# A change to a kernel

A Trainium2 kernel in raw Bass. Each change is traced through the code before it is run; then its result is given, and at the end why.

## The inputs

The reference program's inputs, by name, type and shape:

~~~text
x: float32 [16, 56, 256]
ctx_1024: float32 [16, 1500, 128]
mask_BxS2_bf1: bool [16, 1500]
L0_xattn_Wq: float32 [256, 2048]
L0_xattn_Wk: float32 [128, 1024]
L0_xattn_Wv: float32 [128, 1024]
L0_xattn_Wo: float32 [2048, 256]
L0_ffn_factors: float32 [8, 256, 256]
L0_ffn_bias: float32 [256]
L1_xattn_Wq: float32 [256, 2048]
L1_xattn_Wk: float32 [128, 2048]
L1_xattn_Wv: float32 [128, 2048]
L1_xattn_Wo: float32 [2048, 256]
L1_xattn_gq: float32 [128]
L1_xattn_gk: float32 [128]
L1_ffn_w_router: float32 [256, 16]
L1_ffn_we1: float32 [16, 256, 128]
L1_ffn_we3: float32 [16, 256, 128]
L1_ffn_we2: float32 [16, 128, 256]
L1_ffn_ws1: float32 [256, 512]
L1_ffn_ws3: float32 [256, 512]
L1_ffn_ws2: float32 [512, 256]
~~~

## The kernel

This version passes the check below. Parts that the changes do not touch are left out, as marked.

~~~python
from collections import namedtuple
from contextlib import ExitStack
import concourse.bass as bass
# ... lines 4 to 9 stand in the diff
AX = mybir.AxisListType
B, QS, D = 16, 56, 256
S, C = 1500, 128
H, HD, G0 = 16, 128, 8
KT, NT = 125, 12
QW, HALF = H * QS, H * QS // 2
TT, NTT = 112, 8
KC = D // 128
RANK, E, HS = 8, 16, 512
NEXP = E + HS // 128
# ... lines 20 to 26 stand in the diff
NG = 4
DVE_G = 3
STEPS = ["MMMMMA"] * 3 + ["MMMNNA"] * 3 + ["NNNNNA"] * 2 + ["TNNNNNA"] + ["NNNNNA"] * 3
SIDE = "".join(STEPS)
NSIDE = len(SIDE)
STEP_AT = [sum(len(x) for x in STEPS[:t]) for t in range(NT + 1)]
SIDE_V = sum(x != "A" for x in SIDE)
SIDE_A = SIDE.count("A")
assert (SIDE.count("M"), SIDE.count("N"), SIDE_A) == (QBLK * NMC, NT * DVE_G, NT) and NSIDE % 2 == 1
def need(eng, sem, value):
    if isinstance(value, int) and value <= 0:
        return
    eng.wait_ge(sem, value)
def side_number(k):
    return SIDE[:k].count(SIDE[k])
def side_done(s, batch, k):
    if SIDE[k] == "A":
        return s.side_act, SIDE_A * batch + SIDE[:k + 1].count("A")
    return s.side_dve, SIDE_V * batch + sum(x != "A" for x in SIDE[:k + 1])
def layer_norm_vector(dve, m, s):
# ... lines 47 to 52 left out
    dve.tensor_scalar(m.vareps[:, :], m.meanvar[:, :, 1], LN_EPS, None, ALU.add).then_inc(s.ln_var, 1)
    dve.wait_ge(s.ln_std, 1)
    dve.reciprocal(m.rstd[:, :], m.std[:, :]).then_inc(s.ln_rstd, 1)
    dve.wait_ge(s.ln_rstd, 1)
    for j in range(NTT):
        dve.tensor_scalar(m.xn[:, j, :], m.x[:, j, :], m.meanvar[:, j, 0:1], m.rstd[:, j:j + 1],
                          ALU.subtract, ALU.mult).then_inc(s.xn, 1)
# ... lines 60 to 63 left out
def semaphores(sem, tag, names):
    return namedtuple("Semaphores", names)(*[sem(f"{tag}_{n}") for n in names])
class Buffers:
    pass
class Banks:
    def __init__(self, jobs, sems, count=8):
        self.jobs, self.sems, self.count = jobs, sems, count
    def number(self, n):
        return sum(j[0] == self.jobs[n][0] for j in self.jobs[:n + 1])
    def wait_free(self, pe, n):
        if n >= self.count:
            pe.wait_ge(self.sems[self.jobs[n - self.count][0]], self.number(n - self.count))
def before_attention(nc, m, a, tag, sem):
    s = semaphores(sem, tag, LN_SEMAPHORES + ["ld_x", "ld_mask", "ld_const", "ld_w0", "ld_w1", "const", "ready", "on_act", "on_dve", "xnT",
                 "fold", "w_hi", "g_hi", "mcount"])
    jobs = [("act", "fold", i) for i in range(8)]
# ... lines 80 to 84 left out
    with ExitStack() as ctx:
        sb = lambda n, sh, dt: ctx.enter_context(nc.sbuf_tensor(f"{tag}_{n}", sh, dt))
# ... lines 87 to 97 left out
        def _(sp):
            sp.dma_start(wqT[:, :, :], a.wqT0).then_inc(s.ld_w0, 16)
            sp.dma_start(wkT0[:, :, :], a.wkT0).then_inc(s.ld_w0, 16)
            sp.dma_start(m.x[:, :, :], a.x).then_inc(s.ld_x, 16)
            sp.dma_start(wkT1[:, :, :], a.wkT1).then_inc(s.ld_w1, 16)
            sp.dma_start(wk1[:, :], a.wk1).then_inc(s.ld_w1, 16)
# ... lines 104 to 109 stand in the diff
            act.wait_ge(s.ld_w1, 32)
            act.activation(m.norm_hi[:, DVE_G * 512:], wk1[:, :], ACT.Copy).then_inc(s.w_hi, 1)
            for n, (who, kind, i) in enumerate(jobs):
                bank = bk[n % 8]
                if kind == "fold":
                    act.wait_ge(s.ready, n + 1)
                    act.activation(fold[:, 2 * i:2 * i + 2, :, :], bank[:, :], ACT.Copy, scale=SCALE).then_inc(s.on_act, 1)
                elif kind == "gram":
                    act.wait_ge(s.ready, n + 1)
                    act.activation(m.norm_hi[:, 512 * i:512 * i + 512], bank[:, :], ACT.Copy).then_inc(s.g_hi, 1)
                elif kind == "turn":
                    act.wait_ge(s.ready, n + 1)
                    act.activation(m.xnT[:, i // 2, HALF * (i % 2):HALF * (i % 2) + HALF], bank[:, 0:HALF],
                                   ACT.Copy).then_inc(s.on_act, 1)
                elif who == "act":
                    act.wait_ge(s.ready, n + 1)
                    h, half = i // 2, i % 2
                    act.activation(m.qs[:, 8 * half:8 * half + 8, h, :],
                                   bank[:, 0:HALF].rearrange("p (b q) -> p b q", q=QS), ACT.Copy).then_inc(s.on_act, 1)
        @block.vector
        def _(dve):
            dve.memset(m.ones[:, :], 1.0).then_inc(s.const, 1)
            dve.memset(m.ones8[:, :].bitcast(F32), 1.0).then_inc(s.const, 1)
            dve.memset(m.eps[:, :], RMS_EPS).then_inc(s.const, 1)
            dve.wait_ge(s.ld_x, 16)
            layer_norm_vector(dve, m, s)
            dve.wait_ge(s.ld_mask, 16)
            dve.tensor_scalar(m.mask_bias[:, :, :], masku[:, :, :], MASKED, -MASKED, ALU.mult, ALU.add).then_inc(s.const, 1)
            dve.tensor_copy(maskf[:, :, :], masku[:, :, :]).then_inc(s.mcount, 1)
            dve.wait_ge(s.mcount, 1)
            dve.tensor_reduce(msum[:, :], maskf[:, :, :], AX.X, ALU.add).then_inc(s.mcount, 1)
# ... lines 141 to 143 left out
            for n, (who, kind, i) in enumerate(jobs):
# ... lines 145 to 148 left out
                if kind == "gram":
                    dve.wait_ge(s.g_hi, i + 1)
                    cols = slice(512 * i, 512 * i + 512)
                    dve.tensor_tensor(m.norm_lo[:, cols], bank[:, :], m.norm_hi[:, cols].bitcast(F32),
                                      ALU.subtract).then_inc(s.on_dve, 1)
                elif kind == "valid":
                    dve.tensor_scalar(m.valid[:, :], bank[:, 0:B], 1.0, None, ALU.min).then_inc(s.on_dve, 1)
                else:
                    h, half = i // 2, i % 2
                    dve.tensor_copy(m.qs[:, 8 * half:8 * half + 8, h, :],
                                    bank[:, 0:HALF].rearrange("p (b q) -> p b q", q=QS)).then_inc(s.on_dve, 1)
        @block.tensor
        def _(pe):
            for n, (who, kind, i) in enumerate(jobs):
# ... lines 163 to 176 left out
                        last = pe.matmul(bank[:, 128 * c:128 * c + 128], wkT1[:, h, :], wkT1[:, h, :],
                                         start=True, stop=True)
                elif kind == "valid":
                    pe.wait_ge(s.mcount, 2)
                    pe.wait_ge(s.const, 1)
# ... lines 182 to 188 stand in the diff
                        last = pe.transpose(bank[:, TT * c:TT * c + TT], m.xn[:, j, 128 * (i // 2):128 * (i // 2) + 128],
                                            m.ident[0:TT, 0:TT])
                else:
                    if i == 0:
                        pe.wait_ge(s.on_act, 12)
                    h, half = i // 2, i % 2
                    for kc in range(KC):
                        last = pe.matmul(bank[:, 0:HALF], fold[:, h, kc, :], m.xnT[:, kc, HALF * half:HALF * half + HALF],
# ... lines 197 to 225 stand in the diff
            msq = sb("msq", [KT, NT, 12], F32)
            msqa = sb("msqa", [KT, NT, 4], F32)
# ... lines 228 to 238 stand in the diff
            with eng.Fori(1, B // 2 - 1) as i:
                body(2 * i, 0, True, True)
# ... lines 241 to 256 stand in the diff
            def body(b, par, nxt, nxt2):
                if nxt:
                    load_nat(b + 1, 1 - par)
                if nxt2:
                    load_land(b + 2)
                    if first:
# ... lines 263 to 272 left out
        def _(act):
            def high_parts(b, par):
                act.wait_ge(s.ld_land, 16 * (b + 1))
                need(act, s.scores, NT * (b - 1))
                act.activation(chi[par][:, :], land[:, :], ACT.Copy).then_inc(s.ctx_hi, 1)
# ... lines 278 to 286 stand in the diff
                if t == 0:
                    need(act, s.rk_pre, 2 * b)
                bank = side[(k + par) % 2]
                for c in range(4):
                    sq = bank[0:KT, 128 * c:128 * c + 128]
                    last = act.activation(sq, sq, ACT.Square, accum_out=msqa[:, t, c:c + 1])
                last.then_inc(s.side_act, 1)
            def exp(b, par, t):
                if first:
                    act.wait_ge(s.scores, NT * b + t + 1)
                    src = slots[0:KT, slot_of(par, t), :, 0:HALF]
# ... lines 298 to 311 stand in the diff
                if first:
                    act.activation(dst, psO[:, :, 0:HALF], ACT.Copy, scale=m.valid[:, bass.ds(b, 1)]).then_inc(s.o_raw, 1)
                else:
# ... lines 315 to 353 stand in the diff
                    q, v = side_done(s, b - 1, SIDE.rindex("M"))
# ... lines 355 to 377 stand in the diff
                mask_row(1)
            batches(pool, body)
        @block.vector
        def _(dve):
            def max_chunk(b, par, k):
                i = side_number(k)
                j, c = i // NMC, i % NMC
                dve.wait_ge(s.side_pe, NSIDE * b + k + 1)
                if i == 0:
                    dve.wait_ge(s.mask_row, b + 1)
                    need(dve, s.negmax, b)
                bank = side[(k + par) % 2][0:TT, 0:MC]
                dve.sem_inc(s.dve_passed, 1)
                dve.tensor_tensor_reduce(bank, bank, mrow[:, MC * c:MC * c + MC], 1.0, -3.0e38, ALU.add, ALU.max,
                                         mx[:, j, c:c + 1]).then_inc(s.side_dve, 1)
                if i == QBLK * NMC - 1:
                    q, v = side_done(s, b, k)
                    dve.wait_ge(q, v)
                    dve.tensor_reduce(negmax[:, :], mx[:, :, :], AX.X, ALU.max, negate=True).then_inc(s.negmax, 1)
            def spread_shift(b, par, k):
                dve.wait_ge(s.side_pe, NSIDE * b + k + 1)
                need(dve, s.scores, NT * (b - 1))
                src = side[(k + par) % 2][0:QBLK, 0:TT].unsqueeze(1).to_broadcast([QBLK, QBLK, TT])
                dve.tensor_tensor(shift[par][:, :].rearrange("p (j c) -> p j c", c=TT), src,
                                  m.diag[:, :].rearrange("p (j c) -> p j c", c=TT), ALU.mult).then_inc(s.side_dve, 1)
            def norms(b, par, k):
# ... lines 404 to 412 stand in the diff
                dve.wait_ge(s.side_pe, NSIDE * b + k + 1)
# ... lines 414 to 420 stand in the diff
                {"M": max_chunk, "N": norms, "T": spread_shift}[SIDE[k]](b, par, k)
            def norms_out(b):
                dve.wait_ge(s.side_dve, SIDE_V * (b + 1))
                dve.wait_ge(s.side_act, SIDE_A * (b + 1))
                dst = m.rk[:, bass.ds(b, 1), :, :].rearrange("p o t h -> p (o t) h")
                dve.tensor_scalar(dst[:, :, 0:12], msq[:, :, :], 1.0 / HD, RMS_EPS, ALU.mult, ALU.add).then_inc(s.rk_pre, 1)
                dve.tensor_scalar(dst[:, :, 12:16], msqa[:, :, :], 1.0 / HD, RMS_EPS, ALU.mult, ALU.add).then_inc(s.rk_pre, 1)
            def scale_scores(b, par, t):
                dve.wait_ge(s.scores, NT * b + t + 1)
                need(dve, s.probs, NT * b + t - 1)
                src = slots[0:KT, slot_of(par, t), :, 0:HALF].rearrange("p a (h q) -> p a h q", q=QS)
# ... lines 432 to 509 stand in the diff
                if k == 0:
                    pe.wait_ge(s.ctx_hi, b + 1)
                    pe.wait_ge(s.q_hi, b + 1)
                if k >= 2:
                    pe.wait_ge(*side_done(s, b, k - 2))
                elif not (isinstance(b, int) and b == 0):
                    pe.wait_ge(*side_done(s, b - 1, k - 2 + NSIDE))
                if kind == "M":
                    j, c = i // NMC, i % NMC
                    last = pe.matmul(bank[0:TT, 0:MC], qhi[par][:, TT * j:TT * j + TT], chi[par][:, MC * c:MC * c + MC],
                                     start=True, stop=True)
                elif kind == "T":
                    pe.wait_ge(s.negmax, b + 1)
                    last = pe.transpose(bank[0:QBLK, 0:TT], negmax[:, :], m.ident[0:TT, 0:TT])
                else:
                    t, g = (i // DVE_G, i % DVE_G) if kind == "N" else (i, DVE_G)
                    keys, cols = slice(KT * t, KT * t + KT), slice(512 * g, 512 * g + 512)
                    if kind == "A":
                        if t == 0:
                            pe.wait_ge(s.ctx_lo, b + 1)
                        pe.matmul(bank[0:KT, :], clo[par][:, keys], m.norm_hi[:, cols], start=True, stop=False)
                    pe.matmul(bank[0:KT, :], chi[par][:, keys], m.norm_lo[:, cols], start=kind == "N", stop=False)
# ... lines 532 to 558 stand in the diff
    jobs += [("dve", "out", i) for i in range(4)]
    jobs += [("act", "turn", i) for i in range(4)]
    jobs += [("dve", "ffn", j) for j in range(NTT)]
    jobs += [("act", "turn2", i) for i in range(4)]
    banks = Banks(jobs, {"act": s.on_act, "dve": s.on_dve})
    with ExitStack() as ctx:
        sb = lambda n, sh, dt: ctx.enter_context(nc.sbuf_tensor(f"{tag}_{n}", sh, dt))
# ... lines 566 to 570 left out
        fac = sb("fac", [128, KC, RANK, D], F32)
# ... lines 572 to 577 left out
        sq = [sb(f"sq{i}", [HD, HALF], F32) for i in range(2)]
        std = [sb(f"std{i}", [HD, HALF], F32) for i in range(2)]
        qn = [sb(f"qn{i}", [HD, HALF], F32) for i in range(2)]
        block = ctx.enter_context(nc.Block())
        NQ = 2 * H
        first_q = len(jobs)
# ... lines 584 to 589 stand in the diff
            sp.dma_start(wq[:, :, :], a.wq1).then_inc(s.ld_wq, 16)
            sp.dma_start(wkT[:, :, :], a.wkT1).then_inc(s.ld_wk, 16)
            sp.dma_start(gains[:, :], a.gains).then_inc(s.ld_g, 16)
        @block.scalar
        def _(act):
            for n, (who, kind, i) in enumerate(jobs):
# ... lines 596 to 603 left out
                act.wait_ge(s.ready, n + 1)
                if kind == "vo":
                    act.activation(vo[:, 2 * i:2 * i + 2, :], bank[:, :], ACT.Copy).then_inc(s.on_act, 1)
                elif kind == "outT":
                    act.activation(yT[:, i // 2, HALF * (i % 2):HALF * (i % 2) + HALF], bank[:, 0:HALF],
                                   ACT.Copy).then_inc(s.on_act, 1)
                else:
                    act.activation(m.xnT[:, i // 2, HALF * (i % 2):HALF * (i % 2) + HALF], bank[:, 0:HALF],
                                   ACT.Copy).then_inc(s.on_act, 1)
            for n in range(NQ + 3):
                if n < NQ:
                    act.wait_ge(s.q, n + 1)
                    need(act, s.ms, n - 1)
                    act.activation(sq[n % 2][:, :], bk[n % 4][:, 0:HALF], ACT.Square).then_inc(s.sq, 1)
                if 1 <= n <= NQ:
                    act.wait_ge(s.ms, n)
                    need(act, s.rinv, n - 2)
                    act.activation(std[(n - 1) % 2][:, :], bk[4 + (n - 1) % 2][:, 0:HALF], ACT.Sqrt, bias=m.eps[:, 0:1],
                                   scale=1.0 / HD).then_inc(s.std, 1)
                if n >= 3:
                    k = n - 3
                    act.wait_ge(s.qf, k + 1)
                    act.activation(m.qs[:, 8 * (k % 2):8 * (k % 2) + 8, k // 2, :],
# ... lines 627 to 632 stand in the diff
            dve.tensor_scalar(gain[:, :], gains[:, 0:1], gains[:, 1:2], SCALE, ALU.mult, ALU.mult).then_inc(s.gain, 1)
            for n, (who, kind, i) in enumerate(jobs):
                bank = bk[n % 8]
                if kind == "turn" and i == 0:
                    dve.wait_ge(s.on_dve, 4)
                    layer_norm_vector(dve, m, s1)
                    dve.wait_ge(s.ld_bias, 16)
                    dve.wait_ge(s1.xn, NTT)
                    dve.tensor_tensor(m.x[:, :, :], m.x[:, :, :], bias[:, :].unsqueeze(1).to_broadcast([TT, NTT, D]),
                                      ALU.add).then_inc(s.bias, 1)
                    dve.wait_ge(s.rk_std, 1)
                    dve.reciprocal(m.rk[:, :, :, :], m.rk[:, :, :, :]).then_inc(s.rk_inv, 1)
                if kind == "turn2" and i == 0:
                    dve.wait_ge(s.on_dve, 4 + NTT)
# ... lines 647 to 649 left out
                dve.wait_ge(s.ready, n + 1)
                if kind == "out":
                    dve.tensor_tensor(m.x[:, 2 * i:2 * i + 2, :], bank[0:TT, :].rearrange("p (j d) -> p j d", d=D),
                                      m.x[:, 2 * i:2 * i + 2, :], ALU.add).then_inc(s.on_dve, 1)
                else:
                    if i == 0:
                        dve.wait_ge(s.bias, 1)
                    dve.scalar_tensor_tensor(m.x[:, i, :], bank[0:TT, 0:D], float(RANK) ** -0.5, m.x[:, i, :],
                                             ALU.mult, ALU.add).then_inc(s.on_dve, 1)
            dve.wait_ge(s.gain, 1)
            for n in range(NQ):
                dve.wait_ge(s.std, n + 1)
                need(dve, s.qf, n - 1)
                dve.reciprocal(qn[n % 2][:, :], std[n % 2][:, :]).then_inc(s.rinv, 1)
# ... lines 664 to 725 left out
def after_attention(nc, m, a, out, tag, sem):
    s = semaphores(sem, tag, LN_SEMAPHORES + ["ld_wv", "ld_wo", "ld_r", "ready", "on_act", "on_dve", "logit", "exp", "rt", "cw", "st",
                 "ld_e0", "ld_e1", "h1", "h3", "silu", "hid", "y", "add", "cwe", "st_out"])
    jobs = [("act", "vo", i) for i in range(8)]
# ... lines 730 to 734 left out
    with ExitStack() as ctx:
        sb = lambda n, sh, dt: ctx.enter_context(nc.sbuf_tensor(f"{tag}_{n}", sh, dt))
# ... lines 737 to 864 left out
        def _(pe):
            for n, (who, kind, i) in enumerate(jobs):
# ... lines 867 to 900 left out
                last.then_inc(s.ready, 1)
            pe.wait_ge(s.logit, 2)
            def body(e, par):
# ... lines 904 to 916 left out
                for j in range(NTT):
# ... lines 918 to 920 left out
                    last = pe.matmul(bk[4 + j // 2][0:TT, D * (j % 2):D * (j % 2) + D], hid[par][:, TT * j:TT * j + TT],
                                     w[:, 512:512 + D], start=True, stop=True)
                    if j % 2 == 1:
                        last.then_inc(s.y, 1)
            experts(pe, body)
def build(nc, a, out):
    with ExitStack() as ctx:
# ... lines 928 to 954 stand in the diff
def kernel(**inputs):
    import numpy as np
    import concourse.bacc as bacc
    from concourse import mybir as _mybir
    from concourse.bass_utils import run_bass_kernel_spmd as run
# ... lines 960 to 969 left out
    arrays = {
        "x": c(i["x"].reshape(8, 112, 256).transpose(1, 0, 2)),
        "ctxT": c(ctx.transpose(2, 0, 1)),
        "ctxN": c(ctx.reshape(16, 12, 125, 128).transpose(0, 2, 1, 3)),
        "mask": c(mask),
# ... lines 975 to 980 stand in the diff
        "factors": c(i["L0_ffn_factors"].reshape(8, 2, 128, 256).transpose(2, 1, 0, 3)),
        "bias": i["L0_ffn_bias"].reshape(1, 256),
        "wq1": chunks(i["L1_xattn_Wq"]), "wkT1": heads(i["L1_xattn_Wk"], 16), "wvT1": heads(i["L1_xattn_Wv"], 16),
        "wk1": c(i["L1_xattn_Wk"][:, 1536:]),
# ... lines 985 to 997 left out
~~~

## The check

Each version is built for the chip and then run in the instruction-level simulator with its race detector on. The run must end, and the outputs must be finite and agree with the reference within bounds. A version can fail by a data race, a semaphore race, a deadlock, NaN or inf, wrong values, a read of memory that it has not written, or a refusal by the build. The simulator fills memory that was never written with NaN and refuses most reads of bytes that still belong to an earlier tile.

## Change 1, to the kernel above

~~~diff
--- before.py
+++ after.py
@@ -4,6 +4,7 @@
 from concourse import mybir
 F32 = mybir.dt.float32
 F32R = mybir.dt.float32r
+BF16 = mybir.dt.bfloat16
 U8 = mybir.dt.uint8
 ALU = mybir.AluOpType
 ACT = mybir.ActivationFunctionType
@@ -20,7 +21,7 @@
 TOPK = 4
 LN_EPS = 1e-5
 RMS_EPS = 1e-5
-MASKED = 30000.0
+MASKED = 32768.0
 SCALE = float(HD) ** -0.5
 MC, NMC = 500, 3
 QBLK = 8
@@ -104,6 +105,8 @@
             sp.dma_start(masku[:, :, :], a.mask_cols).then_inc(s.ld_mask, 16)
             sp.dma_start(m.ident[:, :], a.ident).then_inc(s.ld_const, 16)
             sp.dma_start(m.diag[:, :], a.diag).then_inc(s.ld_const, 16)
+            sp.dma_start(m.row_of[:, :, :], a.row_of).then_inc(s.ld_const, 16)
+            sp.dma_start(m.pick[:, :, :], a.pick).then_inc(s.ld_const, 16)
         @block.scalar
         def _(act):
             layer_norm_scalar(act, m, s)
@@ -182,7 +185,7 @@
                     last = pe.matmul(bank[:, 0:B], m.ones[0:KT, :], msum[:, :], start=True, stop=True)
                 elif kind == "turn":
                     if i == 0:
-                        pe.wait_ge(s.ld_const, 32)
+                        pe.wait_ge(s.ld_const, 64)
                         pe.wait_ge(s.xn, NTT)
                     for c in range(4):
                         j = 4 * (i % 2) + c
@@ -197,29 +200,33 @@
                                          start=kc == 0, stop=kc == KC - 1)
                 last.then_inc(s.ready, 1)
 def attention(nc, m, a, tag, sem, first):
-    names = ["ld_land", "ld_nat0", "ld_nat1", "ld_mask", "ctx_hi", "ctx_lo", "q_hi", "q_lo", "nat_hi", "xq", "mask_row",
-             "scores", "scaled", "probs", "pv", "acc", "den", "inv", "o_raw", "o_done", "side_pe", "side_dve",
-             "side_act", "negmax", "shift", "rk_pre", "dve_passed", "pool_passed"]
-    s = semaphores(sem, tag, names)
-    ld_nat = [s.ld_nat0, s.ld_nat1]
+    s = semaphores(sem, tag, [
+        "ld_land", "ld_nat", "ld_mask", "ctx_hi", "ctx_lo", "q_hi", "q_lo", "nat_hi", "nat_lo", "xq", "mask_row",
+        "scores", "scaled", "probs", "p_hi", "p_lo0", "p_lo1", "pv", "acc", "den", "inv", "spread", "o_raw", "o_done",
+        "side_pe", "side_dve", "side_act", "negmax", "rk_pre", "dve_passed", "pool_passed"])
     consumed = s.probs if first else s.scaled
+    LAG = 1 if first else 2
+    NP = 2 if first else 3
+    POOL_LO = NT // 2 if first else 0
     with ExitStack() as ctx:
         sb = lambda n, sh, dt: ctx.enter_context(nc.sbuf_tensor(f"{tag}_{n}", sh, dt))
         psum = lambda n, sh: ctx.enter_context(nc.psum_tensor(f"{tag}_{n}", sh, F32))
         land = sb("land", [C, S], F32)
         chi = [sb(f"chi{i}", [C, S], F32R) for i in range(2)]
         clo = [sb(f"clo{i}", [C, S], F32R) for i in range(2)]
-        nat = [sb(f"nat{i}", [KT, NT, C], F32) for i in range(2)]
+        nat = sb("nat", [KT, NT, C], F32)
+        nhi = [sb(f"nhi{i}", [KT, NT, C], F32R) for i in range(2)]
+        nlo = [sb(f"nlo{i}", [KT, NT, C], F32R) for i in range(2)]
         qhi = [sb(f"qhi{i}", [C, QW], F32R) for i in range(2)]
         qlo = [sb(f"qlo{i}", [C, QW], F32R) for i in range(2)]
-        P = [sb(f"probs{i}", [KT, QW], F32) for i in range(3)]
-        acc = [sb(f"acc{i}", [KT, QW], F32) for i in range(2)]
-        inv = sb("inv", [128, QW], F32)
+        P = [sb(f"probs{i}", [KT, QW], F32) for i in range(NP)]
+        phi = [sb(f"phi{i}", [KT, QW], F32R) for i in range(NP)]
+        plo = [sb(f"plo{i}", [KT, QW], F32R) for i in range(NP)]
+        acc = sb("acc", [KT, QW], F32)
+        inv = sb("inv", [QBLK, TT], F32)
         if first:
-            nathi = sb("nathi", [KT, NT, C], F32R)
-            xq = sb("xq", [KT, NT, C], F32)
             masku = sb("masku", [TT, S], U8)
-            mrow = sb("mrow", [TT, S], F32)
+            mrow = sb("mrow", [TT, S], BF16)
             mx = sb("mx", [TT, QBLK, NMC], F32)
             negmax = sb("negmax", [TT, QBLK], F32)
             shift = [sb(f"shift{i}", [QBLK, QW], F32R) for i in range(2)]
@@ -228,11 +235,19 @@
             side = [psum(f"side{i}", [128, 512]) for i in range(2)]
         else:
             scaled = [sb(f"scaled{i}", [KT, QW], F32) for i in range(2)]
+            norm_banks = psum("norm", [128, 2, 512])
         slots = psum("slots", [128, 2, 2, 512])
         psO = psum("psO", [128, 2, 512])
         block = ctx.enter_context(nc.Block())
         def slot_of(par, t):
-            return par if t == 0 else (par + 1 + t) % 2
+            return (par, 1 - par)[t] if first and t < 2 else (par + 1 + t) % 2 if first else t % 2
+        def norm_slot(par):
+            return slots[:, par, :, :] if first else norm_banks[:, :, :]
+        def low_done(eng, b, t):
+            if POOL_LO:
+                eng.wait_ge((s.p_lo0, s.p_lo1)[t % 2], POOL_LO * b + t // 2 + 1)
+            else:
+                eng.wait_ge(s.p_lo1, NT * b + t + 1)
         def batches(eng, body):
             body(0, 0, True, True)
             body(1, 1, True, True)
@@ -241,16 +256,21 @@
                 body(2 * i + 1, 1, True, True)
             body(B - 2, 0, True, False)
             body(B - 1, 1, False, False)
+        def ahead(b, par, t, nxt):
+            if t + LAG < NT:
+                return [(b, par, t + LAG)]
+            return [(b + 1, 1 - par, t + LAG - NT)] if nxt else []
         @block.sync
         def _(sp):
             def load_land(b):
                 need(sp, s.ctx_lo, b)
                 sp.dma_start(land[:, :], a.ctxT[:, bass.ds(b, 1), :]).then_inc(s.ld_land, 16)
             def load_nat(b, par):
-                need(sp, s.pv, NT * (b - 1))
                 if first:
-                    need(sp, s.xq, b - 1)
-                sp.dma_start(nat[par][:, :, :], a.ctxN[bass.ds(b, 1), :, :, :]).then_inc(ld_nat[par], 16)
+                    need(sp, s.side_dve, SIDE_V * b)
+                else:
+                    need(sp, s.nat_lo, b)
+                sp.dma_start(nat[:, :, :], a.ctxN[bass.ds(b, 1), :, :, :]).then_inc(s.ld_nat, 16)
             def load_mask(b):
                 need(sp, s.mask_row, b)
                 sp.dma_start(masku[:, :], a.mask[bass.ds(b, 1), :].to_broadcast([TT, S])).then_inc(s.ld_mask, 16)
@@ -278,9 +298,9 @@
                 act.activation(qhi[par][:, :], m.qs[:, bass.ds(b, 1), :, :].rearrange("p o h q -> p (o h q)"),
                                ACT.Copy).then_inc(s.q_hi, 1)
             def nat_high(b, par):
-                act.wait_ge(ld_nat[par], 16 * (b // 2 + 1))
-                need(act, s.xq, b)
-                act.activation(nathi[:, :, :], nat[par][:, :, :], ACT.Copy).then_inc(s.nat_hi, 1)
+                act.wait_ge(s.ld_nat, 16 * (b + 1))
+                need(act, s.pv, NT * (b - 1))
+                act.activation(nhi[par][:, :, :], nat[:, :, :], ACT.Copy).then_inc(s.nat_hi, 1)
             def norms(b, par, k):
                 t = side_number(k)
                 act.wait_ge(s.side_pe, NSIDE * b + k + 1)
@@ -298,14 +318,19 @@
                 else:
                     act.wait_ge(s.scaled, NT * b + t + 1)
                     src = scaled[t % 2][:, :].rearrange("p (a c) -> p a c", a=2)
-                need(act, s.pv, NT * b + t - 2)
-                need(act, s.acc, (NT - 1) * b + (max(1, t - 3) if t >= 3 else t - 2))
-                dst = P[t % 3][:, :].rearrange("p (a c) -> p a c", a=2)
+                need(act, s.pv, NT * b + t + 1 - NP)
+                if t >= NP:
+                    need(act, s.acc, (NT - 1) * b + max(1, t - NP))
+                else:
+                    need(act, s.acc, (NT - 1) * b + t + 1 - NP)
+                dst = P[t % NP][:, :].rearrange("p (a c) -> p a c", a=2)
                 if first:
                     bias = m.mask_bias[:, bass.ds(b, 1), t].rearrange("p o -> p o")
                     act.activation(dst, src, ACT.Exp, bias=bias).then_inc(s.probs, 1)
                 else:
                     act.activation(dst, src, ACT.Exp).then_inc(s.probs, 1)
+                act.wait_ge(s.probs, NT * b + t + 1)
+                act.activation(phi[t % NP][:, :], P[t % NP][:, :], ACT.Copy).then_inc(s.p_hi, 1)
             def values_out(b):
                 act.wait_ge(s.pv, NT * b + NT)
                 dst = m.qs[:, bass.ds(b, 1), :, :].rearrange("p o (a h) q -> p (o a) (h q)", a=2)
@@ -315,39 +340,41 @@
                     act.activation(dst, psO[:, :, 0:HALF], ACT.Copy).then_inc(s.o_raw, 1)
             def body(b, par, nxt, nxt2):
                 for t in range(NT):
-                    if t < NT - 1:
-                        exp(b, par, t + 1)
-                    else:
-                        if nxt2:
-                            high_parts(b + 2, par)
-                        if nxt:
-                            exp(b + 1, 1 - par, 0)
+                    if t == NT - LAG and nxt2:
+                        high_parts(b + 2, par)
+                    for tile in ahead(b, par, t, nxt):
+                        exp(*tile)
+                    if nxt and t == 1:
+                        nat_high(b + 1, 1 - par)
                     if first and nxt:
-                        if t == 1:
-                            nat_high(b + 1, 1 - par)
                         for k in range(STEP_AT[t], STEP_AT[t + 1]):
                             if SIDE[k] == "A":
                                 norms(b + 1, 1 - par, k)
                 values_out(b)
             high_parts(0, 0)
-            if first:
-                nat_high(0, 0)
+            nat_high(0, 0)
             act.wait_ge(s.ctx_lo, 1)
             high_parts(1, 1)
             if first:
                 for k in range(NSIDE):
                     if SIDE[k] == "A":
                         norms(0, 0, k)
-            exp(0, 0, 0)
+            for t in range(LAG):
+                exp(0, 0, t)
             batches(act, body)
         @block.gpsimd
         def _(pool):
             def low_parts(b, par):
                 pool.wait_ge(s.ctx_hi, b + 1)
                 pool.tensor_tensor(clo[par][:, :], land[:, :], chi[par][:, :].bitcast(F32), ALU.subtract).then_inc(s.ctx_lo, 1)
-                pool.wait_ge(s.q_hi, b + 1)
-                pool.tensor_tensor(qlo[par][:, :], m.qs[:, bass.ds(b, 1), :, :].rearrange("p o h q -> p (o h q)"),
-                                   qhi[par][:, :].bitcast(F32), ALU.subtract).then_inc(s.q_lo, 1)
+                if first:
+                    pool.wait_ge(s.q_hi, b + 1)
+                    pool.tensor_tensor(qlo[par][:, :], m.qs[:, bass.ds(b, 1), :, :].rearrange("p o h q -> p (o h q)"),
+                                       qhi[par][:, :].bitcast(F32), ALU.subtract).then_inc(s.q_lo, 1)
+            def nat_low(b, par):
+                pool.wait_ge(s.nat_hi, b + 1)
+                pool.tensor_tensor(nlo[par][:, :, :], nat[:, :, :], nhi[par][:, :, :].bitcast(F32),
+                                   ALU.subtract).then_inc(s.nat_lo, 1)
             def mask_row(b):
                 pool.wait_ge(s.ld_mask, 16 * (b + 1))
                 if not (isinstance(b, int) and b == 0):
@@ -355,23 +382,33 @@
                     pool.wait_ge(q, v)
                 pool.sem_inc(s.pool_passed, 1)
                 pool.tensor_scalar(mrow[:, :], masku[:, :], MASKED, -MASKED, ALU.mult, ALU.add).then_inc(s.mask_row, 1)
+            def prob_low(b, par, t):
+                pool.wait_ge(s.p_hi, NT * b + t + 1)
+                pool.tensor_tensor(plo[t % NP][:, :], P[t % NP][:, :], phi[t % NP][:, :].bitcast(F32),
+                                   ALU.subtract).then_inc(s.p_lo0, 1)
             def add(b, par, t):
                 pool.wait_ge(s.probs, NT * b + t + 1)
                 if t == 1:
-                    need(pool, s.den, b - 1)
-                    pool.tensor_tensor(acc[par][:, :], P[0][:, :], P[1][:, :], ALU.add).then_inc(s.acc, 1)
+                    need(pool, s.den, b)
+                    pool.tensor_tensor(acc[:, :], P[0][:, :], P[1][:, :], ALU.add).then_inc(s.acc, 1)
                 else:
                     pool.wait_ge(s.acc, (NT - 1) * b + t - 1)
-                    pool.tensor_tensor(acc[par][:, :], acc[par][:, :], P[t % 3][:, :], ALU.add).then_inc(s.acc, 1)
+                    pool.tensor_tensor(acc[:, :], acc[:, :], P[t % NP][:, :], ALU.add).then_inc(s.acc, 1)
             def body(b, par, nxt, nxt2):
-                for t in range(1, NT):
-                    add(b, par, t)
+                for t in range(NT):
+                    if POOL_LO and t % 2 == 0:
+                        prob_low(b, par, t)
+                    if t > 0:
+                        add(b, par, t)
+                    if t == 3 and nxt and first:
+                        nat_low(b + 1, 1 - par)
                     if t == 8 and first and nxt2:
                         mask_row(b + 2)
                 if nxt2:
                     low_parts(b + 2, par)
             low_parts(0, 0)
             if first:
+                nat_low(0, 0)
                 mask_row(0)
             low_parts(1, 1)
             if first:
@@ -404,9 +441,8 @@
                 i = side_number(k)
                 t, g = i // DVE_G, i % DVE_G
                 if i == 0:
-                    dve.wait_ge(s.nat_hi, b + 1)
-                    need(dve, s.side_dve, SIDE_V * b)
-                    dve.scalar_tensor_tensor(xq[:, :, :], nat[par][:, :, :], 2.0, nathi[:, :, :].bitcast(F32),
+                    dve.wait_ge(s.nat_lo, b + 1)
+                    dve.scalar_tensor_tensor(nat[:, :, :], nat[:, :, :], 2.0, nhi[par][:, :, :].bitcast(F32),
                                              ALU.mult, ALU.subtract).then_inc(s.xq, 1)
                     dve.wait_ge(s.xq, b + 1)
                     need(dve, s.rk_pre, 2 * b)
@@ -414,7 +450,7 @@
                 bank = side[(k + par) % 2]
                 for c in range(4):
                     u = bank[0:KT, 128 * c:128 * c + 128]
-                    last = dve.tensor_tensor_reduce(u, u, xq[:, t, :], 1.0, 0.0, ALU.mult, ALU.add,
+                    last = dve.tensor_tensor_reduce(u, u, nat[:, t, :], 1.0, 0.0, ALU.mult, ALU.add,
                                                     msq[:, t, 4 * g + c:4 * g + c + 1])
                 last.then_inc(s.side_dve, 1)
             def side_job(b, par, k):
@@ -432,78 +468,125 @@
                 rk = m.rk[:, bass.ds(b, 1), t, :].rearrange("p o (a h) -> p (o a) h", a=2).unsqueeze(3)
                 dve.tensor_tensor(scaled[t % 2][:, :].rearrange("p (a h q) -> p a h q", a=2, q=QS), src,
                                   rk.to_broadcast([KT, 2, H // 2, QS]), ALU.mult).then_inc(s.scaled, 1)
+            def prob_low(b, par, t):
+                dve.wait_ge(s.p_hi, NT * b + t + 1)
+                dve.tensor_tensor(plo[t % NP][:, :], P[t % NP][:, :], phi[t % NP][:, :].bitcast(F32),
+                                  ALU.subtract).then_inc(s.p_lo1, 1)
+            def nat_low(b, par):
+                dve.wait_ge(s.nat_hi, b + 1)
+                dve.tensor_tensor(nlo[par][:, :, :], nat[:, :, :], nhi[par][:, :, :].bitcast(F32),
+                                  ALU.subtract).then_inc(s.nat_lo, 1)
+            def query_low(b, par):
+                dve.wait_ge(s.q_hi, b + 1)
+                dve.tensor_tensor(qlo[par][:, :], m.qs[:, bass.ds(b, 1), :, :].rearrange("p o h q -> p (o h q)"),
+                                  qhi[par][:, :].bitcast(F32), ALU.subtract).then_inc(s.q_lo, 1)
+            def invert(b, par):
+                dve.wait_ge(s.den, b + 1)
+                dve.reciprocal(inv[:, :], norm_slot(par)[0:QBLK, 0, 0:TT]).then_inc(s.inv, 1)
             def normalise(b, par):
-                dve.wait_ge(s.den, b + 1)
-                need(dve, s.o_done, b)
-                dve.reciprocal(inv[:, :].rearrange("p (a c) -> p a c", a=2), slots[:, par, :, 0:HALF]).then_inc(s.inv, 1)
-                dve.wait_ge(s.inv, b + 1)
+                dve.wait_ge(s.spread, b + 1)
                 dve.wait_ge(s.o_raw, b + 1)
-                o = m.qs[:, bass.ds(b, 1), :, :].rearrange("p o h q -> p (o h q)")
-                dve.tensor_tensor(o, o, inv[:, :], ALU.mult).then_inc(s.o_done, 1)
+                o = m.qs[:, bass.ds(b, 1), :, :].rearrange("p o (a h) q -> p (o a) (h q)", a=2)
+                dve.tensor_tensor(o, norm_slot(par)[:, :, 0:HALF], o, ALU.mult).then_inc(s.o_done, 1)
             def body(b, par, nxt, nxt2):
+                start = isinstance(b, int) and b == 0
                 for t in range(NT):
                     if not first:
-                        if t < NT - 1:
-                            scale_scores(b, par, t + 1)
-                        elif nxt:
-                            scale_scores(b + 1, 1 - par, 0)
+                        for tile in ahead(b, par, t, nxt):
+                            scale_scores(*tile)
+                    if t == 0 and not start:
+                        invert(b - 1, par)
+                    if t == 1 and not start:
+                        normalise(b - 1, par)
+                    if POOL_LO:
+                        if t % 2:
+                            prob_low(b, par, t)
+                    elif t < NT - 1:
+                        prob_low(b, par, t + 1)
                     elif nxt:
+                        prob_low(b + 1, 1 - par, 0)
+                    if not first and nxt and t == 4:
+                        nat_low(b + 1, 1 - par)
+                    if first and nxt:
                         for k in range(STEP_AT[t], STEP_AT[t + 1]):
                             if SIDE[k] != "A":
                                 side_job(b + 1, 1 - par, k)
+                if not first and nxt2:
+                    query_low(b + 2, par)
                 if first and nxt:
                     norms_out(b + 1)
-                normalise(b, par)
             if first:
                 for k in range(NSIDE):
                     if SIDE[k] != "A":
                         side_job(0, 0, k)
                 norms_out(0)
             else:
-                scale_scores(0, 0, 0)
+                nat_low(0, 0)
+                query_low(0, 0)
+                query_low(1, 1)
+                for t in range(LAG):
+                    scale_scores(0, 0, t)
+                prob_low(0, 0, 0)
             batches(dve, body)
+            invert(B - 1, 0)
+            normalise(B - 1, 0)
         @block.tensor
         def _(pe):
-            def scores(b, par, t):
+            def scores_half(b, par, t, half):
                 slot = slot_of(par, t)
-                if t == 0:
-                    pe.wait_ge(s.ctx_lo, b + 1)
-                    pe.wait_ge(s.q_lo, b + 1)
-                    if first:
-                        pe.wait_ge(*side_done(s, b, SIDE.index("T")))
-                    need(pe, consumed, NT * b - 1)
-                elif t == 1:
-                    pe.wait_ge(consumed, NT * b + 1)
-                elif t == 2:
-                    need(pe, s.inv, b)
-                else:
-                    pe.wait_ge(consumed, NT * b + t - 1)
+                if half == 0:
+                    if t == 0:
+                        pe.wait_ge(s.ctx_lo, b + 1)
+                        pe.wait_ge(s.q_lo, b + 1)
+                        if first:
+                            pe.wait_ge(*side_done(s, b, SIDE.index("T")))
+                    if not first:
+                        need(pe, consumed, NT * b + t - 1)
+                    elif t < 3:
+                        need(pe, consumed, NT * b + (t - 1 if t != 2 else 2))
+                    elif t == 3:
+                        need(pe, s.o_done, b)
+                    else:
+                        pe.wait_ge(consumed, NT * b + t - 1)
                 keys = slice(KT * t, KT * t + KT)
-                for a_ in range(2):
-                    cols = slice(HALF * a_, HALF * a_ + HALF)
-                    out = slots[0:KT, slot, a_, 0:HALF]
-                    pe.matmul(out, clo[par][:, keys], qhi[par][:, cols], start=True, stop=False)
-                    pe.matmul(out, chi[par][:, keys], qlo[par][:, cols], start=False, stop=False)
-                    last = pe.matmul(out, chi[par][:, keys], qhi[par][:, cols], start=False, stop=not first)
-                    if first:
-                        last = pe.matmul(out, m.ones8[:, :], shift[par][:, cols], start=False, stop=True)
-                last.then_inc(s.scores, 1)
-            def values(b, par, t):
-                pe.wait_ge(s.probs, NT * b + t + 1)
-                if t == 0:
-                    pe.wait_ge(ld_nat[par], 16 * (b // 2 + 1))
-                    need(pe, s.o_raw, b)
-                for a_ in range(2):
-                    last = pe.matmul(psO[:, a_, 0:HALF], nat[par][:, t, :], P[t % 3][:, HALF * a_:HALF * a_ + HALF],
-                                     start=t == 0, stop=t == NT - 1)
-                last.then_inc(s.pv, 1)
+                cols = slice(HALF * half, HALF * half + HALF)
+                out = slots[0:KT, slot, half, 0:HALF]
+                pe.matmul(out, clo[par][:, keys], qhi[par][:, cols], start=True, stop=False)
+                pe.matmul(out, chi[par][:, keys], qlo[par][:, cols], start=False, stop=False)
+                last = pe.matmul(out, chi[par][:, keys], qhi[par][:, cols], start=False, stop=not first)
+                if first:
+                    last = pe.matmul(out, m.ones8[:, :], shift[par][:, cols], start=False, stop=True)
+                if half == 1:
+                    last.then_inc(s.scores, 1)
+            def values_half(b, par, t, half):
+                if half == 0:
+                    low_done(pe, b, t)
+                    pe.wait_ge(s.p_hi, NT * b + t + 1)
+                    if t == 0:
+                        pe.wait_ge(s.nat_lo, b + 1)
+                        need(pe, s.o_raw, b)
+                cols = slice(HALF * half, HALF * half + HALF)
+                out = psO[:, half, 0:HALF]
+                pe.matmul(out, nlo[par][:, t, :], phi[t % NP][:, cols], start=t == 0, stop=False)
+                pe.matmul(out, nhi[par][:, t, :], plo[t % NP][:, cols], start=False, stop=False)
+                last = pe.matmul(out, nhi[par][:, t, :], phi[t % NP][:, cols], start=False, stop=t == NT - 1)
+                if half == 1:
+                    last.then_inc(s.pv, 1)
             def sums(b, par):
                 pe.wait_ge(s.acc, (NT - 1) * (b + 1))
-                pe.wait_ge(consumed, NT * b + NT)
-                for a_ in range(2):
-                    last = pe.matmul(slots[:, par, a_, 0:HALF], m.ones[0:KT, :], acc[par][:, HALF * a_:HALF * a_ + HALF],
+                if first:
+                    pe.wait_ge(consumed, NT * B if isinstance(b, int) and b == B - 1 else NT * (b + 1) + 1)
+                need(pe, s.o_done, b)
+                for j in range(QBLK):
+                    last = pe.matmul(norm_slot(par)[0:QBLK, 0, 0:TT], m.row_of[0:KT, j, :], acc[:, TT * j:TT * j + TT],
+                                     start=j == 0, stop=j == QBLK - 1)
+                last.then_inc(s.den, 1)
+            def spread(b, par):
+                pe.wait_ge(s.inv, b + 1)
+                for j in range(QBLK):
+                    last = pe.matmul(norm_slot(par)[:, j // 4, TT * (j % 4):TT * (j % 4) + TT], m.pick[:, j, :], inv[:, :],
                                      start=True, stop=True)
-                last.then_inc(s.den, 1)
+                last.then_inc(s.spread, 1)
             def side_job(b, par, k):
                 kind, i = SIDE[k], side_number(k)
                 bank = side[(k + par) % 2]
@@ -532,27 +615,38 @@
                     last = pe.matmul(bank[0:KT, :], chi[par][:, keys], m.norm_hi[:, cols], start=False, stop=True)
                 last.then_inc(s.side_pe, 1)
             def body(b, par, nxt, nxt2):
+                start = isinstance(b, int) and b == 0
                 for t in range(NT):
-                    if t < NT - 1:
-                        scores(b, par, t + 1)
-                    elif nxt:
-                        scores(b + 1, 1 - par, 0)
-                    jobs = range(STEP_AT[t], STEP_AT[t + 1]) if first and nxt else range(0)
-                    for k in jobs[:len(jobs) // 2]:
-                        side_job(b + 1, 1 - par, k)
-                    values(b, par, t)
-                    for k in jobs[len(jobs) // 2:]:
-                        side_job(b + 1, 1 - par, k)
-                sums(b, par)
+                    jobs = list(range(STEP_AT[t], STEP_AT[t + 1])) if first and nxt else []
+                    def side_jobs(count):
+                        for k in jobs[:count]:
+                            side_job(b + 1, 1 - par, k)
+                        del jobs[:count]
+                    for half in range(2):
+                        for tile in ahead(b, par, t, nxt):
+                            scores_half(*tile, half)
+                        if half == 1 and t == 0 and not start:
+                            sums(b - 1, par)
+                        if half == 1 and t == 1 and not start:
+                            spread(b - 1, par)
+                        side_jobs(1 + half)
+                    values_half(b, par, t, 0)
+                    side_jobs(1)
+                    values_half(b, par, t, 1)
+                    side_jobs(len(jobs))
             if first:
                 for k in range(NSIDE):
                     side_job(0, 0, k)
-            scores(0, 0, 0)
+            for t in range(LAG):
+                for half in range(2):
+                    scores_half(0, 0, t, half)
             batches(pe, body)
+            sums(B - 1, 0)
+            spread(B - 1, 0)
 def between_layers(nc, m, a, tag, sem):
     s1 = semaphores(sem, tag + "1", LN_SEMAPHORES)
     s2 = semaphores(sem, tag + "2", LN_SEMAPHORES)
-    s = semaphores(sem, tag, ["ld_wv", "ld_wo", "ld_fac", "ld_bias", "ld_wq", "ld_wk", "ld_g", "ready", "on_act", "on_dve", "fac",
+    s = semaphores(sem, tag, ["ld_x", "ld_wv", "ld_wo", "ld_fac", "ld_bias", "ld_wq", "ld_wk", "ld_g", "ready", "on_act", "on_dve", "fac",
                  "gain", "rk_std", "rk_inv", "q", "sq", "ms", "std", "rinv", "qn", "qf", "q_out", "bias"])
     jobs = [("act", "vo", i) for i in range(8)]
     jobs += [("act", "outT", i) for i in range(4)]
@@ -584,6 +678,7 @@
         @block.sync
         def _(sp):
             sp.dma_start(wvT[:, :, :], a.wvT0).then_inc(s.ld_wv, 16)
+            sp.dma_start(m.x[:, :, :], a.x).then_inc(s.ld_x, 16)
             sp.dma_start(wo[:, :, :], a.wo0).then_inc(s.ld_wo, 16)
             sp.dma_start(fac[:, :, :, :], a.factors).then_inc(s.ld_fac, 16)
             sp.dma_start(bias[:, :], a.bias.to_broadcast([TT, D])).then_inc(s.ld_bias, 16)
@@ -627,6 +722,7 @@
                                    bk[6 + k % 2][:, 0:HALF].rearrange("p (b q) -> p b q", q=QS), ACT.Copy).then_inc(s.q_out, 1)
         @block.vector
         def _(dve):
+            dve.wait_ge(s.ld_x, 16)
             dve.wait_ge(s.ld_fac, 16)
             dve.tensor_reduce(fsum[:, :, :], fac[:, :, :, :].rearrange("p k r d -> p k d r"), AX.X, ALU.add).then_inc(s.fac, 1)
             dve.wait_ge(s.ld_g, 16)
@@ -928,27 +1024,33 @@
         sb = lambda n, sh, dt: ctx.enter_context(nc.sbuf_tensor(n, sh, dt))
         sem = lambda n: ctx.enter_context(nc.semaphore(n))
         m = Buffers()
-        m.x = sb("x", [TT, NTT, D], F32)
         m.qs = sb("qs", [128, B, H, QS], F32)
         m.rk = sb("rk", [KT, B, NT, H], F32)
         m.ident = sb("ident", [128, 128], F32)
         m.ones = sb("ones", [128, 128], F32)
-        m.ones8 = sb("ones8", [QBLK, KT], F32R)
-        m.diag = sb("diag", [QBLK, QW], F32)
+        m.row_of = sb("row_of", [128, QBLK, QBLK], F32)
+        m.pick = sb("pick", [QBLK, QBLK, 128], F32)
         m.eps = sb("eps", [128, 1], F32)
-        m.mask_bias = sb("mask_bias", [KT, B, NT], F32)
-        m.valid = sb("valid", [128, B], F32)
-        m.norm_hi = sb("norm_hi", [C, NG * 512], F32R)
-        m.norm_lo = sb("norm_lo", [C, NG * 512], F32R)
         def with_norm_buffers(run, *args):
             with ExitStack() as inner:
                 add = lambda n, sh: inner.enter_context(nc.sbuf_tensor(f"{args[0]}_{n}", sh, F32))
+                if run is before_attention:
+                    m.x = add("x", [TT, NTT, D])
                 m.xn, m.xnT = add("xn", [TT, NTT, D]), add("xnT", [128, KC, QW])
                 m.stats, m.meanvar = add("stats", [TT, NTT, 6]), add("meanvar", [TT, NTT, 2])
                 m.vareps, m.std, m.rstd = add("vareps", [TT, NTT]), add("std", [TT, NTT]), add("rstd", [TT, NTT])
                 run(*args[1:])
-        with_norm_buffers(before_attention, "pre", nc, m, a, "pre", sem)
-        attention(nc, m, a, "l0", sem, True)
+        with ExitStack() as only:
+            for_first = lambda n, sh, dt: only.enter_context(nc.sbuf_tensor(n, sh, dt))
+            m.ones8 = for_first("ones8", [QBLK, KT], F32R)
+            m.diag = for_first("diag", [QBLK, QW], F32)
+            m.mask_bias = for_first("mask_bias", [KT, B, NT], F32)
+            m.valid = for_first("valid", [128, B], F32)
+            m.norm_hi = for_first("norm_hi", [C, NG * 512], F32R)
+            m.norm_lo = for_first("norm_lo", [C, NG * 512], F32R)
+            with_norm_buffers(before_attention, "pre", nc, m, a, "pre", sem)
+            attention(nc, m, a, "l0", sem, True)
+        m.x = sb("x", [TT, NTT, D], F32)
         with_norm_buffers(between_layers, "mid", nc, m, a, "mid", sem)
         attention(nc, m, a, "l1", sem, False)
         with_norm_buffers(after_attention, "post", nc, m, a, out, "post", sem)
@@ -975,6 +1077,8 @@
         "mask_cols": c(mask.reshape(16, 12, 125).transpose(2, 0, 1)),
         "ident": np.eye(128, dtype=np.float32),
         "diag": np.repeat(np.eye(8, dtype=np.float32), 112, axis=1),
+        "row_of": c(np.broadcast_to(np.eye(8, dtype=np.float32), (128, 8, 8))),
+        "pick": np.repeat(np.eye(8, dtype=np.float32)[:, :, None], 128, axis=2),
         "tri": np.tril(np.ones((16, 16), np.float32), -1).reshape(1, 16, 16),
         "wqT0": heads(i["L0_xattn_Wq"], 16), "wkT0": heads(i["L0_xattn_Wk"], 8), "wvT0": heads(i["L0_xattn_Wv"], 8),
         "wo0": c(i["L0_xattn_Wo"].reshape(16, 128, 256).transpose(1, 0, 2)),
~~~

### Trace

1. The diff in order.
- `MASKED` becomes 32768.0 and `mrow` becomes BF16.
- Constants `row_of` and `pick` are loaded; `ld_const` is waited at 64.
- Attention: new semaphores `nat_lo`, `p_hi`, `p_lo0`, `p_lo1`, `spread`; `nat` and `acc` become single; `nhi`, `nlo`, `phi`, `plo` appear; `NP` is 2 or 3 and `LAG` 1 or 2; layer two gets `norm_banks`.
- `slot_of` changes; `norm_slot`, `low_done` and `ahead` are new.
- Sync: `load_nat` waits change.
- ACT: `nat_high` and `exp` change, with a `phi` copy.
- Pool: `nat_low`, `prob_low`, single `acc`.
- DVE: `nat` is rewritten in place; `invert` and `normalise` move into the following batch.
- PE: half tiles, three-term values, `sums` and `spread`.
- `m.x` and six first-layer buffers change scope; between_layers reloads x.

2. Constants. Pre now has four DMAs on `ld_const`, and 64 is their full total. The host `pick` is (8,8,128) with pick[k,j,:] = δkj; `row_of` is (128,8,8), eye on every partition. Both are loaded under the names that attention reads. With a 0/1 mask, `mrow` holds 0 or -32768, both exact in bf16. The reduce takes one PSUM input and the SBUF `mrow`, so one PSUM tensor input only. Closed.

3. Space in layer one, bytes per partition. Globals: 57344 + 12288 + 512 + 512 + 256 + 4096 + 4 = 75012. First-only: 500 + 3584 + 768 + 64 + 8192 + 8192 = 21300. Attention: land 6000, chi and clo 24000, nat 6144, nhi and nlo 24576, q 14336, P/phi/plo 21504, acc 3584, inv 448, masku 1500, mrow 3000, mx and negmax 128, shift 7168, msq and msqa 768: 113156. The total is 209468. The Trainium skill's SBUF page gives 224 KiB less 16 KiB of descriptor scratch, 212992. About 3.5 KB remain, enough for small padding. Layer two: 75012 + 8192 for x + 118512 = 201716. PSUM is 2+4+2 = 8 banks in each layer.

4. Slots in layer one, par 0: t=0 slot 0, t=1 slot 1, t=2 slot 1, t=3 slot 0, t=11 slot 0. The next batch has par 1: t=0 slot 1, t=1 slot 0. Does each write follow the reader? t=0 waits `NT*b - 1`, so tile 10 of b-1, the last user of that slot, is read. t=1 waits `NT*b`, covering tile 11. t=2 waits `NT*b + 2`, covering t=1 in the same slot. t=4 waits NT*b+3, covering t=2. t=3 uses the norm slot and waits `o_done` at b. For b=0 that wait vanishes, but t=2 already waited probs ≥ 2, covering tile 0. Closed.

5. Norm slot. In body b, `sums(b - 1, par)` writes slot par after `NT*(b+1)+1` in its own numbering, so exp(b,0) has read tile 0. The last call, `sums(B - 1, 0)`, waits NT*B instead, since no further tile exists. `invert` waits `den`; `spread` waits `inv` before it overwrites the same columns; `normalise` waits `spread` and `o_raw`; only then does t=3 write. The PSUM page warns of two engines in one bank × quadrant: between den and o_done PE writes slot 1-par, side and psO otherwise, so no bank is shared.

6. Arithmetic. `sums` accumulates eight matmuls into [8,112], giving row j the column sum of block j, started at j==0. `spread` gives inv[j,:] on all partitions at columns 112*(j%4) of bank j//4; 4×112 = 448 = HALF. Each starts its own group on disjoint columns and clears only bits, not data. Values add nlo·phi + nhi·plo + nhi·phi with start on the first at t=0. Correct.

7. P ring, layer one. exp t waits pv ≥ 12b+t-1, so values(t-2) is done; that value waited `low_done`, hence P and phi were read by the subtract. acc: t=2 and t=3 need count 1, the add reading P[0] and P[1]; t=4 needs 2; t=0 needs 11b-1, the add of tile 10. Layer two: t=3 and 4 need 1, t=5 needs 2, t=0 needs 11b-2, the add of tile 9. `low_done`: Pool makes six increments of p_lo0 per batch, DVE six of p_lo1; t=7 wants 6b+4, odd tiles 1,3,5,7. One producer per semaphore. Closed.

8. Single `acc`. Pool at t=1 waits `den` ≥ b, so sums of b-1 has read it; sums waits 11 per batch. Closed.

9. Single `nat`, layer one. Batch 1's load in body 0 waits side_dve SIDE_V, all jobs of batch 0. Those include the N jobs that read the rewritten nat, and the rewrite itself waited `nat_lo`, which follows `nat_hi`. nhi[par] is rewritten after pv NT*(b-1); DVE's read of nhi two batches earlier is ordered through side_dve, the load and `ld_nat`. Layer two's load waits `nat_lo` ≥ b. Closed.

10. Does body b of layer one deadlock? PE t=0: scores(b,1), one side job, sums (needs exp(b,0), issued by ACT in body b-1, and add(b-1,11)). DVE: invert, then jobs. PE t=1: spread; its earlier job k=6 needs DVE's k=4, queued at t=0. DVE then normalises, needing values_out(b-1), whose pv values end body b-1. PE t=2 waits o_done. ACT exp(b,2) needs add(b,1), which needs den from PE t=0. The first N job at t=3 needs Pool's nat_low, which follows add(b,3), from exp(b,3) with scores at PE t=2 and values(b,1). nat_high is ACT t=1 and needs only the load and old pv. No cycle.

11. Layer two. DVE t: scale_scores(t+2) needs exp(t) and PE scores(t+2), whose wait is scaled tile t. prob_low(t+1) needs exp(t+1), ACT iteration t-1. At t=11, prob_low(b+1,0) needs exp(b+1,0), ACT t=10, after high_parts(b+2), which needs scores(b,11), PE t=9. query_low(b+2) follows that. exp(b,3) needs den b through add(b,1); sums at PE t=0 waits o_done b-1, set in body b-1. The prologue does query_low(0) and (1) before the scale; ACT's high_parts(1) needs only ctx_lo 1. No cycle. `norm_banks` is rewritten after o_done and invert follows normalise.

12. `m.x`. Its pre copy is freed after pre; the new one is loaded in mid and DVE, its printed user there, first waits `ld_x` 16. The first-only buffers have no printed use after layer one. Mid and post interiors are partly left out.

13. Weighing. The riskiest access is the norm write into slot par between tiles 0 and 3; `NT * (b + 1) + 1` and `need(pe, s.o_done, b)` close it. The tight SBUF total fits. No fault was met, so a pass is forecast, with residual doubt about bf16 mixing and left-out lines.

Verdict before the run: it passes the check (chance of passing: 80 in 100).

### Result

The version passed the check.

## Why change 1 passed

A near version deadlocked:

~~~text
DeadlockException: Deadlock detected!
simulate(): machine quiescent with 10 timeline(s) still parked — deadlock:
  Core 0: PE waits for DVE, DVE waits for PE.
  The program has branches, so an instruction said to be still to come may never run.
  Core 0: PE is stuck at I-4804 (Matmult, kernel.py:602): l0_side_dve (Sem145) is 122 and must be >= 123. DVE I-12388 (ISA, kernel.py:428) would add 1, but comes 4 instructions after I-2647, where DVE is stuck; 243 more instructions would add to it.
[cut]
~~~

From that version to this one:

~~~diff
--- before.py
+++ after.py
@@ -626,9 +626,9 @@
                         for tile in ahead(b, par, t, nxt):
                             scores_half(*tile, half)
+                        if half == 1 and t == 0 and not start:
+                            sums(b - 1, par)
+                        if half == 1 and t == 1 and not start:
+                            spread(b - 1, par)
                         side_jobs(1 + half)
-                    if t == 0 and not start:
-                        sums(b - 1, par)
-                    if t == 1 and not start:
-                        spread(b - 1, par)
                     values_half(b, par, t, 0)
                     side_jobs(1)
~~~

The place most easily broken is where PE issues `sums` and `spread` among the layer-one side jobs.

In body b, DVE runs `invert(b - 1, par)` at t=0 before any side job, and `normalise(b - 1, par)` at t=1 before that step's jobs. `invert` waits `den`, which `sums` raises; `normalise` waits `spread`. PE's `side_job` k≥2 waits `side_done(s, b, k - 2)`. The deciding rule, from the code, is that each engine issues its own list in order.

In the near version `sums` stood after `side_jobs(1 + half)` of both halves, so after jobs 0, 1 and 2. Job 2 waits for DVE's job 0, which is queued behind `invert`, which waits for the unissued `sums`. The message fits: SIDE_V is 24+36+1 = 61, so 122 is two full batches and 123 is job 0 of batch 2, in body 1. DVE's blocked I-2647 is not described; it is likely `invert`'s wait on `den`.

Here `sums` comes after job 0 only, and the only side job that job 0 waits for is batch b's job NSIDE-2; its other waits, `ctx_hi` and `q_hi`, are raised by ACT. At t=1 only k=6 precedes `spread`, and it needs k=4, done at DVE t=0; k=8, which needs k=6 behind `normalise`, comes after. The same cycle for the near version's `spread` is not run.

On a chip. No chip run of this version is shown, and a pass in the simulator leaves that open.

The trace in hindsight. The forecast was right. Step 10 decided it: "scores(b,1), one side job, sums" is the order that avoids the near version's cycle, and it checked k=6 against k=4. It did not test the later jobs, k=2 on k=0 and k=8 on k=6, and step 13 named the norm-slot write as riskiest instead.

Step 11: "high_parts(1) needs only ctx_lo 1" is false: it also waits `act.wait_ge(s.ld_land, 16 * (b + 1))`, here 32. That load itself needs `ctx_lo` 1, so no cycle follows.

The byte totals recount as 209468 and 201716. Step 12 rested partly on left-out lines. The pass settles for the simulator the doubts over bf16 mixing and the left-out lines.

To carry over. When a kernel moves cross-engine work in among jobs with a two-deep wait on another engine, count how many of those jobs precede it on the issuing queue, and check that none waits for a job queued behind the consumer of the moved work.
